# A change to a kernel

A Trainium2 kernel in raw Bass. Each change is traced through the code before it is run; then its result is given, and at the end why.

## The inputs

From the reference program:

~~~python
kernel_name = 'mk_early_fusion_embed_d1_tok_img1024_r4_e29e15'
~~~

The reference program's inputs, by name, type and shape:

~~~text
x: float32 [32, 3, 96, 96]
x_txt: int32 [32, 77]
L0_tok_W: float32 [256, 768]
L0_tok_b: float32 [256]
L0_tok_cls_token: float32 [1, 1, 256]
L0_tok_pos_enc: float32 [1, 37, 256]
L0_txt_tok_emb: float32 [50257, 256]
L0_txt_pos_emb: float32 [5000, 256]
L0_txt_W_in: float32 [4, 1024, 256]
L0_txt_conv_w: float32 [4, 512, 1, 4]
L0_txt_conv_b: float32 [4, 512]
L0_txt_W_B: float32 [4, 64, 512]
L0_txt_W_C: float32 [4, 512, 64]
L0_txt_D_vec: float32 [4, 512]
L0_txt_W_out: float32 [4, 256, 512]
L0_txt_ln_g: float32 [4, 256]
L0_txt_ln_b: float32 [4, 256]
L0_attn_wqk: float32 [256, 128]
L0_attn_bqk: float32 [128]
L0_attn_gamma: float32 [2, 128]
L0_attn_beta: float32 [2, 128]
L0_attn_wv: float32 [256, 256]
L0_attn_bv: float32 [256]
L0_attn_rel_bias: float32 [32]
L0_ffn_w_router: float32 [8, 256]
L0_ffn_w_gate: float32 [8, 512, 256]
L0_ffn_w_up: float32 [8, 512, 256]
L0_ffn_w_down: float32 [8, 256, 512]
L0_ffn_ln_gamma: float32 [256]
L0_ffn_ln_beta: float32 [256]
~~~

## The kernel

This version passes the check below. Parts that the changes do not touch are left out, as marked.

~~~python
from contextlib import ExitStack
import concourse.bass as bass
from concourse import mybir
F32 = mybir.dt.float32
F32R = mybir.dt.float32r
I32 = mybir.dt.int32
U32 = mybir.dt.uint32
ACT = mybir.ActivationFunctionType
ALU = mybir.AluOpType
AX = mybir.AxisListType.X
P = 128
BATCH, TXT, PATCHES = 32, 77, 36
SEQ = 1 + PATCHES + TXT
D = 256
DC = D // P
IN_CH = 768
INNER, STATE, LAYERS = 512, 64, 4
FC = INNER // P
GB = 4
GROUPS = BATCH // GB
GT = GB * TXT
TILE_ROWS = (104, 104, 100)
TILE_AT = (0, 104, 208)
TR = TILE_ROWS[0]
NT = len(TILE_ROWS)
# ... lines 26 to 31 left out
GS = GB * SEQ
EXPERTS, FFN = 8, 512
TOKENS = BATCH * SEQ
REGION = TOKENS + P + (-TOKENS) % P
FULL_BLOCKS = 2 * TOKENS // P
BLOCKS = FULL_BLOCKS + EXPERTS - 1
BLOCKS += BLOCKS % 2
SPARE = BLOCKS - FULL_BLOCKS
XROWS = EXPERTS * REGION + SPARE * P
YROWS = 2 * TOKENS + (EXPERTS + SPARE) * P
ROW = D + 2
BIAS_CUT = SEQ // 3
COUNT_STEPS = -(-TOKENS // P)
EPS = 1e-5
# ... lines 46 to 62 left out
W_CB = W_CONV + LAYERS * FC * 4
W_D = W_CB + LAYERS * FC
W_LN = W_D + LAYERS * FC
# ... lines 66 to 68 left out
class Chain:
    def __init__(self, eng, sem, per, iteration):
        self.eng, self.sem, self.base, self.n, self.per = eng, sem, iteration * per, 0, per
    def inc(self, instruction):
        instruction.then_inc(self.sem, 1)
        self.n += 1
        assert self.n <= self.per
        return self.n
    def wait(self, n):
        self.eng.wait_ge(self.sem, self.base + n)
    def done(self):
        assert self.n == self.per, self.n
def wait(eng, sem, value):
    if not (isinstance(value, int) and value <= 0):
        eng.wait_ge(sem, value)
def settled(eng, sem):
    eng.sem_inc(sem, 1)
def text_steps(eng, body, before_last=None):
# ... lines 87 to 99 left out
def group_steps(eng, body, pairs):
    body(0, 0)
    body(1, 1)
    with eng.Fori(1, pairs + 1) as pair:
        for k in range(2):
            body(pair * 2 + k, k)
    for g in range(2 * pairs + 2, GROUPS + 2):
        body(g, g % 2)
def has(g):
    return not isinstance(g, int) or 0 <= g < GROUPS
def build(nc, patches, patches_tail, tokens, tok_w, tok_b, cls, pos_enc, tok_emb, pos_emb, w_in, w_b, w_c, w_out,
          small, ln_gb, wqk, wv, bv, rel_bias, w_gate, w_up, w_down, ffn_gb, consts, out):
    ctx = ExitStack()
    with ctx:
        def sb(name, shape, dt=F32):
            return ctx.enter_context(nc.sbuf_tensor(name, shape, dt))
        def sem(name):
            return ctx.enter_context(nc.semaphore(name))
        seq = nc.dram_tensor("seq", (TOKENS, D), F32, kind="Internal").ap()
        xrows = nc.dram_tensor("xrows", (XROWS, ROW), F32, kind="Internal").ap()
        yrows = nc.dram_tensor("yrows", (YROWS, D), F32, kind="Internal").ap()
# ... lines 121 to 130 left out
        minus_half = sb("minus_half", [P, GB])
# ... lines 132 to 134 left out
        dest_i = sb("dest_i", [P, 2], I32)
# ... lines 136 to 145 left out
        def part(arena, cols, shape=None, rows=P):
            v = arena[0:rows, at[0]:at[0] + cols]
            at[0] += cols
            assert at[0] <= arena.shape[1], (at[0], arena.shape)
            return v
        at = [0]
        arena_b = sb("arena_b", [P, 10240])
        at[0] = 0
# ... lines 154 to 170 left out
        with ExitStack() as text_memory:
# ... lines 172 to 179 left out
            xt_hi = text_sb("xt_hi", [P, DC, BATCH * TXT], F32R)
            xt_lo = text_sb("xt_lo", [P, DC, BATCH * TXT], F32R)
# ... lines 182 to 194 left out
        FFN_COLS = DC * EXPERTS * FFN * 2 + FC * EXPERTS * D + 2 * D
        BEFORE_HALVES = TEXT_COLS + 2 * DC * BATCH * TXT + 2 * GT + 3 * INNER + 2 * FC * GT + W_COLS
        assert FFN_COLS <= BEFORE_HALVES
        arena_a = sb("arena_a", [P, BEFORE_HALVES])
        h_all = sb("h_all", [SEQ, BATCH, D])
        padbuf = sb("padbuf", [P, EXPERTS + SPARE, ROW])
        at[0] = 0
        wg_s = part(arena_a, DC * EXPERTS * FFN).rearrange("p (c n) -> p c n", c=DC)
        wu_s = part(arena_a, DC * EXPERTS * FFN).rearrange("p (c n) -> p c n", c=DC)
        wd_s = part(arena_a, FC * EXPERTS * D).rearrange("p (c n) -> p c n", c=FC)
        ffn_s = part(arena_a, 2 * D, rows=SEQ).rearrange("p (s d) -> p s d", s=2)
        m_t = part(arena_a, DC * GS).rearrange("p (c t) -> p c t", c=DC)
        H2 = 2 * W_COLS
        h_flat = h_all[:, :, :].rearrange("p b d -> p (b d)")
        at[0] = FC * GB * PADT
        tokw_s = part(arena_b, IN_CH // P * D).rearrange("p (c d) -> p c d", c=IN_CH // P)
        pat = [part(arena_b, IN_CH // P * PT).rearrange("p (c t) -> p c t", c=IN_CH // P) for _ in range(2)]
# ... lines 212 to 214 left out
        cls_s = h_flat[0:BATCH, H2 + 4 * D:H2 + 5 * D]
        pos0 = h_flat[0:BATCH, H2 + 5 * D:H2 + 6 * D]
        at[0] = 0
        a_n = part(arena_b, GB * D, rows=SEQ).rearrange("p (k d) -> p k d", k=GB)
        a_nt = part(arena_b, DC * GS).rearrange("p (c t) -> p c t", c=DC)
        a_qk = part(arena_b, GS)
        a_q = part(arena_b, GS)
        a_k = part(arena_b, GS)
        a_v = part(arena_b, GB * D, rows=SEQ).rearrange("p (k d) -> p k d", k=GB)
        a_arg = part(arena_b, GS, rows=SEQ)
        a_w = part(arena_b, GS, rows=SEQ)
        a_x = [[part(arena_b, GB * ROW, rows=SEQ).rearrange("p (k d) -> p k d", k=GB) for _ in range(2)]
               for _ in range(2)]
# ... lines 228 to 233 left out
        one = [part(arena_b, GB * 8, rows=SEQ).rearrange("p (k e) -> p k e", k=GB) for _ in range(2)]
        both = part(arena_b, GB * 8, rows=SEQ).rearrange("p (k e) -> p k e", k=GB)
        before = part(arena_b, GB * 8, rows=SEQ).rearrange("p (k e) -> p k e", k=GB)
        place = part(arena_b, GB * 8, rows=SEQ).rearrange("p (k e) -> p k e", k=GB)
        picked = [part(arena_b, GB * 8, rows=SEQ).rearrange("p (k e) -> p k e", k=GB) for _ in range(2)]
# ... lines 239 to 241 left out
        at[0] = 0
# ... lines 243 to 248 left out
        passed = part(arena_b, BLOCKS * EXPERTS).rearrange("p (j e) -> p j e", e=EXPERTS)
        shifts = part(arena_b, BLOCKS * EXPERTS).rearrange("p (j e) -> p j e", e=EXPERTS)
        expert_f = part(arena_b, BLOCKS)
        row_f = part(arena_b, BLOCKS)
        at[0] = 0
        x_g = [part(arena_b, ROW) for _ in range(2)]
        x_gt = [part(arena_b, DC * P).rearrange("p (c t) -> p c t", c=DC) for _ in range(2)]
        f_sg = part(arena_b, FFN)
        f_h = part(arena_b, FFN)
# ... lines 258 to 269 stand in the diff
        ld_text_rest = sem("ld_text_rest")
        ld_layer, split_hi, split_lo = sem("ld_layer"), sem("split_hi"), sem("split_lo")
        split_c_hi, split_c = sem("split_c_hi"), sem("split_c")
        xt_split = sem("xt_split")
# ... lines 274 to 299 left out
        dve_passed, pool_passed, sp_passed, act_passed = (
            sem("dve_passed"), sem("pool_passed"), sem("sp_passed"), sem("act_passed"))
# ... lines 302 to 311 left out
        x_sent = [sem(f"x_sent{k}") for k in range(2)]
        cnt_mm, tb, tbl_ready, pad_ready, pad_sent, spare_sent = (
            sem("cnt_mm"), sem("tb"), sem("tbl_ready"), sem("pad_ready"), sem("pad_sent"), sem("spare_sent"))
        x_in = [sem(f"x_in{k}") for k in range(2)]
# ... lines 316 to 323 stand in the diff
        SML = lambda at_, *_: sml[:, at_:at_ + 1]
        seq_b = seq.rearrange("(b s) d -> b s d", s=SEQ)
        def conv_w(layer, c, tap):
            return SML(W_CONV + (layer * FC + c) * 4 + tap)
        def group_rows(tile, g):
            return tile[:, bass.ds(g * (NT * D), NT * D)].rearrange("p (j d) -> p j d", j=NT)
# ... lines 330 to 335 stand in the diff
            while t < TILE_AT[j] + TILE_ROWS[j]:
                b, p = divmod(t, TXT)
                m = min(TXT - p, TILE_AT[j] + TILE_ROWS[j] - t)
                pieces.append((j, t - TILE_AT[j], m, b, p))
# ... lines 340 to 342 left out
        def load_layer(eng, layer):
            for dst, src in ((w_raw[:, 0:WIN_COLS].rearrange("p (c n) -> p c n", c=DC), w_in[:, layer]),
                             (w_raw[:, WIN_COLS:].rearrange("p (c n) -> p c n", c=FC), w_out[:, layer]),
                             (wc_raw[0:STATE, :], w_c[:, layer]), (wc_raw[STATE:P, :], w_c[:, layer])):
                eng.dma_start(dst, src).then_inc(ld_layer, 16)
        SPLITS = GROUPS - 2
        SPLIT_COLS = W_COLS // SPLITS
        assert SPLIT_COLS * SPLITS == W_COLS
        def split_part(g):
            return bass.ds(g * SPLIT_COLS - 2 * SPLIT_COLS, SPLIT_COLS)
        def in_half(half, layer, d, cut):
            return half[layer % 2][:, d * 2 * INNER + cut.start:d * 2 * INNER + cut.stop]
        def out_half(half, layer, c):
# ... lines 356 to 361 stand in the diff
            for k in range(2):
                sp.dma_start(pat[k][:, :, :], patches[k]).then_inc(ld_pat[k], 16)
            sp.dma_start(cst[:, :], consts).then_inc(ld_cst, 16)
            sp.dma_start(sml[:, :], small).then_inc(ld_cst, 16)
            def store_patches(i, k, seqs=PT_SEQS):
                sp.wait_ge(pat_ready, i + 1)
                for q in range(seqs):
                    sp.dma_start(seq_b[bass.ds(i * PT_SEQS + q, 1), 1:1 + PATCHES, :].rearrange("b s d -> (b s) d"),
                                 pat_out[k][q * PATCHES:(q + 1) * PATCHES, :]).then_inc(seq_stored[k], 16)
            with sp.Fori(0, PT_FULL // 2 - 1) as pair:
                for k in range(2):
                    i = pair * 2 + k
                    sp.wait_ge(pat_mm, i + 1)
                    sp.dma_start(pat[k][:, :, :], patches[bass.ds(i + 2, 1)].rearrange("a p c t -> (a p) c t"))\
# ... lines 376 to 392 left out
            def store_text(g):
                sp.wait_ge(x_kept, g + (LAYERS * GROUPS + 1))
                settled(sp, sp_passed)
                rows = group_rows(xtok, g)
                for j, r0, m, b, p in pieces:
                    sp.dma_start(seq_b[bass.ds(g * GB + b, 1), 1 + PATCHES + p:1 + PATCHES + p + m, :]
                                 .rearrange("b s d -> (b s) d"), rows[r0:r0 + m, j, :]).then_inc(seq_stored[2], 16)
            def load_fused(g):
                sp.wait_ge(seq_stored[2], g * (16 * PIECES) + 16 * PIECES)
                settled(sp, sp_passed)
                wait(sp, ld_h, g * 16)
                settled(sp, sp_passed)
                sp.dma_start(h_all[:, bass.ds(g * GB, GB), :],
                             seq_b[bass.ds(g * GB, GB)].rearrange("b s d -> s b d")).then_inc(ld_h, 16)
            store_text(0)
            load_fused(0)
            with sp.Fori(1, GROUPS // 2) as g:
                store_text(g)
                load_fused(g)
            with sp.Fori(GROUPS // 2, GROUPS) as g:
                store_text(g)
            sp.wait_ge(seq_stored[2], 16 * PIECES * GROUPS)
            with sp.Fori(GROUPS // 2, GROUPS) as g:
                load_fused(g)
            sp.dma_start(ffn_s, ffn_gb.partition_broadcast(SEQ)).then_inc(ld_late, 16)
            for dst, src in ((wg_s, w_gate), (wu_s, w_up), (wd_s, w_down)):
                sp.dma_start(dst, src).then_inc(ld_ffn, 16)
# ... lines 420 to 425 stand in the diff
                sp.dma_start(xrows[bass.ds(row, P), :], padbuf[:, e, :]).then_inc(pad_sent, 16)
            sp.wait_ge(pad_sent, 16 * EXPERTS)
            sp.wait_ge(spare_sent, 16)
            for k in range(2):
                sp.wait_ge(x_sent[k], 16 * 2 * GB * (GROUPS // 2))
            sp.wait_ge(tbl_ready, 2)
            def load_block(j, k):
                row = sp.value_load(row_i[0:1, bass.ds(j, 1)], min_val=0, max_val=XROWS - P)
                sp.dma_start(x_g[k], xrows[bass.ds(row, P), :]).then_inc(x_in[k], 16)
            load_block(0, 0)
            load_block(1, 1)
            with sp.Fori(1, BLOCKS // 2) as pair:
                for k in range(2):
                    j = pair * 2 + k
# ... lines 440 to 454 stand in the diff
            act.dma_start(tokens_s[:, :], tokens).then_inc(ld_toks, 16)
            act.dma_start(tokb, tok_b.partition_broadcast(PT)).then_inc(ld_pos, 16)
            for q in range(PT_SEQS):
                act.dma_start(posb[q * PATCHES:(q + 1) * PATCHES, :], pos_enc[1:1 + PATCHES, :]).then_inc(ld_pos, 16)
            act.dma_start(cls_s, cls.partition_broadcast(BATCH)).then_inc(ld_pos, 16)
            act.dma_start(pos0, pos_enc[0].partition_broadcast(BATCH)).then_inc(ld_pos, 16)
# ... lines 461 to 471 left out
            def xt_copy(t, g, layer, d):
                act.wait_ge(pe_t, t * 2 + (d + 1))
                wait(act, xt_split, t * 2 + (d - 1))
                hi = xt_hi[:, d, bass.ds(g * GT, GT)]
# ... lines 476 to 478 left out
                else:
                    gain, bias = (SML(W_LN + (layer * DC + d) * 2 + k) for k in range(2))
                    act.activation(x_full[d], bank[7][:, 0:GT], ACT.Identity, bias=bias, scale=gain)
                    act.activation(hi, bank[7][:, 0:GT], ACT.Identity, bias=bias, scale=gain).then_inc(act_xt, 1)
# ... lines 483 to 493 left out
            with act.Fori(1, GROUPS // 2) as g:
# ... lines 495 to 498 left out
            with act.Fori(GROUPS // 2, GROUPS) as g:
# ... lines 500 to 505 left out
            def text_step(layer, g):
# ... lines 507 to 510 left out
                if layer < LAYERS:
                    for c in range(FC):
# ... lines 513 to 516 left out
                        act.activation(acc[:, c, :], bank[c][:, 0:GT], ACT.Identity,
                                       bias=SML(W_CB + layer * FC + c), scale=conv_w(layer, c, 3)).then_inc(act_x, 1)
                if layer < LAYERS - 1 and not isinstance(g, int):
                    split_weights(layer + 1, split_part(g))
                if 0 <= lb < LAYERS:
                    act.wait_ge(pe_b, sb_ + 1)
                    wait(act, dve_scan, sb_)
                    act.activation(bu, bank[4][:, 0:GT], ACT.Copy, scale=0.05).then_inc(act_b, 1)
# ... lines 525 to 543 left out
                if layer < LAYERS:
                    for c in range(FC):
                        act.wait_ge(dve_conv, s * 12 + (9 + c))
                        if not isinstance(s, int) or s > 0:
# ... lines 548 to 557 left out
            def attn_step(g, k):
                if has(g):
                    for d in range(DC):
                        act.wait_ge(a_tr, g * 2 + (d + 1))
                        wait(act, a_vm, g * 2)
                        act.activation(a_nt[:, d, :], bank[d][:, 0:GS], ACT.Copy).then_inc(a_trc, 1)
                if has(g - 2):
                    for d in range(DC):
                        act.wait_ge(m_tr, (g - 2) * 2 + (d + 1))
                        wait(act, m_lm, g - 2)
                        act.activation(m_t[:, d, :], bank[(6, 0)[d]][:, 0:GS], ACT.Copy).then_inc(m_trc, 1)
                if has(g - 1):
# ... lines 570 to 572 left out
                if has(g):
                    act.wait_ge(a_qkm, g + 1)
                    wait(act, a_qkd, g)
                    act.activation(a_qk, bank[2][:, 0:GS], ACT.Silu, bias=SML(W_QK)).then_inc(a_qks, 1)
                    act.wait_ge(a_qks, g + 1)
                    wait(act, a_sm, g)
                    act.activation(a_q, a_qk, ACT.Identity, bias=SML(W_QK + 3), scale=SML(W_QK + 1))
                    act.activation(a_k, a_qk, ACT.Identity, bias=SML(W_QK + 4), scale=SML(W_QK + 2))\
                        .then_inc(a_qkd, 1)
                if has(g - 2):
                    act.wait_ge(m_norm, g - 1)
                    act.activation(a_x[k][1][:, :, 0:D], a_x[k][0][:, :, 0:D], ACT.Copy).then_inc(m_row2, 1)
                if has(g):
                    gate_values(g, 0)
                if has(g - 2):
                    act.wait_ge(m_gap, g - 1)
                    act.activation(gap_tanh, gap, ACT.Tanh, scale=0.5).then_inc(m_wt, 1)
                if has(g):
                    gate_values(g, 1)
            group_steps(act, attn_step, GROUPS // 2 - 2)
# ... lines 593 to 601 left out
            def back_half(j, k):
                act.wait_ge(f_dm, j + 1)
                wait(act, y_sent[k], (j - k) * 8)
                act.wait_ge(f_dest, j + 1)
                act.activation(f_y[k], bank[4 + k][:, 0:D], ACT.Copy, scale=row_wt[:, k:k + 1]).then_inc(f_yc, 1)
# ... lines 607 to 614 left out
            expert_step(1, 1)
            expert_step(2, 0)
            with act.Fori(1, BLOCKS // 2 - 1) as pair:
                expert_step(pair * 2 + 1, 1)
                expert_step(pair * 2 + 2, 0)
# ... lines 620 to 639 stand in the diff
            for g in range(GROUPS):
                wait(pool, emb_ready[g % 2], g // 2 * (16 * NT))
                for j in range(NT):
                    m = TILE_ROWS[j]
                    pool.indirect_dma_start(group_rows(xtok, g)[0:m, j, :], None, tok_emb,
                                            bass.IndirectOffsetOnAxis(ap=tokens_s[0:m, g * NT + j:g * NT + j + 1], axis=0))\
# ... lines 646 to 653 left out
            pool.memset(minus_half[:, :], -0.5).then_inc(zeroed, 1)
# ... lines 655 to 673 left out
            def finish_rows(lt, gt, layer, g):
                s = lt * GROUPS + gt
                pool.wait_ge(dve_stats, s + 1)
                settled(pool, pool_passed)
                pool.tensor_scalar(rstd[:, 1, :], mv[:, :, 1], EPS, None, ALU.add).then_inc(pool_var, 1)
                pool.wait_ge(pool_var, s + 1)
                pool.tensor_tensor(rstd[:, 0, :], rstd[:, 1, :], minus_half[0:TR, 0:NT], ALU.pow).then_inc(pool_rstd, 1)
                if layer < LAYERS - 1 and not isinstance(g, int):
                    split_weights(layer + 1, split_part(g), g + ((layer + 1) * SPLITS - 1))
                pool.wait_ge(dve_n, (s + GROUPS) * NT + NT)
                gain = gb_s[:, lt, 0:1, :].broadcast_to([TR, NT, D])
                bias = gb_s[:, lt, 1:2, :].broadcast_to([TR, NT, D])
                pool.tensor_tensor(ng, n, gain, ALU.mult).then_inc(pool_ng, 1)
                pool.wait_ge(pool_ng, s + 1)
                pool.tensor_tensor(group_rows(xtok, gt), ng, bias, ALU.add).then_inc(x_kept, 1)
                if lt < LAYERS - 1:
                    t = s + GROUPS
                    for d in range(DC):
                        pool.wait_ge(act_xt, t * 2 + (d + 1))
                        cols = bass.ds(gt * GT, GT)
                        pool.tensor_tensor(xt_lo[:, d, cols], x_full[d], xt_hi[:, d, cols].bitcast(F32), ALU.subtract)\
                            .then_inc(xt_split, 1)
            def rsqrt(mv_, rs, stats_sem, count, chain, rstd_sem):
                pool.wait_ge(stats_sem, count)
                settled(pool, pool_passed)
                v = chain.inc(pool.tensor_scalar(rs[:, 1, :], mv_[:, :, 1], EPS, None, ALU.add))
                chain.wait(v)
                pool.tensor_tensor(rs[:, 0, :], rs[:, 1, :], minus_half[0:SEQ, 0:GB], ALU.pow).then_inc(rstd_sem, 1)
            def norm_ahead(g):
                rsqrt(a_mv, a_rs, a_stats, g + 1, Chain(pool, a_var, 1, g), a_rstd)
            text_steps(pool, text_step, lambda: norm_ahead(0))
            def attn_step(g, k):
                if isinstance(g, int) and g == 0:
                    pool.wait_ge(x_kept, (LAYERS + 1) * GROUPS)
                    pool.memset(padbuf[:, :, :], 0.0).then_inc(pad_zero, 1)
                if has(g - 1):
                    rsqrt(m_mv, m_rs, m_stats, g, Chain(pool, m_var, 1, g - 1), m_rstd)
                if has(g + 2):
                    norm_ahead(g + 2)
                if has(g - 2):
                    pool.wait_ge(m_row2, g - 1)
                    pool.wait_ge(m_slot, g - 1)
                    for r in range(2):
                        for b in range(GB):
                            settled(pool, pool_passed)
                            pool.indirect_dma_start(xrows, bass.IndirectOffsetOnAxis(ap=slot_i[k][:, r, b:b + 1], axis=0),
                                                    a_x[k][r][:, b, :], None).then_inc(x_sent[k], 16)
            norm_ahead(1)
            group_steps(pool, attn_step, GROUPS // 2 - 2)
            def send(j, k):
# ... lines 724 to 757 stand in the diff
                pe.wait_ge(ld_pat[k], turn_ * 16 + 16)
                wait(pe, pat_ready, i - 1)
                for c in range(IN_CH // P):
                    mm = pe.matmul(bank[k][0:m, 0:D], pat[k][:, c, 0:m], tokw_s[:, c, :], start=(c == 0),
                                   stop=(c == IN_CH // P - 1))
# ... lines 763 to 779 left out
            with pe.Fori(2, PT_FULL // 2) as pair:
                for k in range(2):
                    turn_embedding(pair * 2 + (k - 2))
                    patch_tile(pair * 2 + k, k, PT, pair)
# ... lines 784 to 795 left out
            def text_step(layer, g):
# ... lines 797 to 801 left out
                if layer < LAYERS and isinstance(g, int) and g == 0:
                    pe.wait_ge(split_lo, (layer + 1) * SPLITS)
                if layer == 1 and isinstance(g, int) and g == 0:
                    pe.wait_ge(ld_text_rest, 32)
                def in_product(l, group, c, out_):
                    pairs = [(w, x, d) for d in range(DC) for w, x in ((w_hi, xt_hi), (w_lo, xt_hi), (w_hi, xt_lo))]
                    for i, (w, x, d) in enumerate(pairs):
                        mm = pe.matmul(out_, in_half(w, l, d, slice(c * P, (c + 1) * P)), x[:, d, bass.ds(group * GT, GT)],
# ... lines 810 to 830 left out
                def input_chunk(c):
                    wait(pe, *((dve_c, (s - 1) * 4), (act_g, (s - 2) * 4 + 3), (act_g, (s - 1) * 4),
                               (dve_c, (s - 2) * 4 + 2))[c])
                    if isinstance(s, int) and s == 1:
# ... lines 835 to 1013 left out
        def _(dve):
            dve.wait_ge(ld_pos, 16 * (3 + PT_SEQS))
            dve.tensor_tensor(posb, posb, tokb, ALU.add).then_inc(posb_ready, 1)
            dve.tensor_tensor(cls_s, cls_s, pos0, ALU.add).then_inc(cls_ready, 1)
            dve.wait_ge(posb_ready, 1)
            def patch_tile(i, k, m, turn_):
                dve.wait_ge(pat_mm, i + 1)
                wait(dve, seq_stored[k], turn_ * (16 * PT_SEQS))
                dve.tensor_tensor(pat_out[k][0:m, :], bank[k][0:m, 0:D], posb[0:m, :], ALU.add).then_inc(pat_ready, 1)
            def embed(g, k, turn_):
# ... lines 1024 to 1027 left out
                for (p, j), count in zip(cuts, (2, 1)):
                    dve.tensor_tensor(n[p, j, :], rows[p, j, :], pos_s[p, j, :], ALU.add).then_inc(dve_n, count)
# ... lines 1030 to 1083 left out
            def text_step(layer, g):
# ... lines 1085 to 1114 left out
                if 0 <= lt < LAYERS:
# ... lines 1116 to 1119 left out
                    for j in range(NT):
                        m = TILE_ROWS[j]
                        dve.tensor_scalar(n[0:m, j, :], z[0:m, j, :], mv[0:m, j, 0:1], rstd[0:m, 0, j:j + 1],
                                          ALU.subtract, ALU.mult).then_inc(dve_n, 1)
                if late:
                    dve.wait_ge(act_b, sb_ + 1)
                    wait(dve, act_hs, sb_)
                    dve.tensor_tensor_scan(hs, decay, bu, 0.0, ALU.mult, ALU.add).then_inc(dve_scan, 1)
# ... lines 1128 to 1136 left out
                if late:
                    for c in range(FC):
                        dve.wait_ge(pe_c, sb_ * 4 + (c + 1))
                        dve.wait_ge(pe_b, sb_ + 1)
                        dve.scalar_tensor_tensor(u[:, c, :], u[:, c, :], SML(W_D + lb * FC + c),
                                                 bank[(2, 3, 4, 0)[c]][:, 0:GT], ALU.mult, ALU.add).then_inc(dve_c, 1)
                    for c in range(FC):
                        dve.wait_ge(dve_c, sb_ * 4 + (c + 1))
                        dve.wait_ge(act_g, sb_ * 4 + (c + 1))
                        dve.tensor_tensor(u[:, c, :], u[:, c, :], sg[:, c, :], ALU.mult).then_inc(dve_gated, 1)
# ... lines 1147 to 1151 left out
            def taps(layer, s, which, first, chunks=range(FC)):
                v = first
                for tap in which:
                    for c in chunks:
# ... lines 1156 to 1160 left out
                        dve.scalar_tensor_tensor(a, xin[:, c, :, tap:tap + TXT], conv_w(layer, c, tap), a,
                                                 ALU.mult, ALU.add).then_inc(dve_conv, 1)
                        v += 1
            rows_of = lambda g: h_all[:, bass.ds(g * GB, GB), :]
            def norm_stats(src, st, mv_, chain, stats_sem):
                for b in range(GB):
                    settled(dve, dve_passed)
                    v = chain.inc(dve.bn_stats(st[:, b, :], src[:, b, :]))
                for b in range(GB):
                    chain.wait(v - GB + 1 + b)
                    settled(dve, dve_passed)
                    i = dve.bn_aggr(mv_[:, b, :], st[:, b, :])
                i.then_inc(stats_sem, 1)
# ... lines 1174 to 1186 left out
            wide = lambda t: t.unsqueeze(1).broadcast_to([SEQ, GB, SEQ])
            def scale_scores(g):
# ... lines 1189 to 1191 left out
                dve.scalar_tensor_tensor(v3(a_arg), v3(bank[4][0:SEQ, 0:GS]), 1.0 / (SEQ * LAP_STD), wide(bias_t[:, :]),
                                         ALU.mult, ALU.add).then_inc(a_rec, 1)
                dve.wait_ge(a_rec, g * 3 + 1)
                dve.tensor_scalar(a_arg, a_arg, TINY, None, ALU.add).then_inc(a_sa, 1)
# ... lines 1196 to 1198 left out
                dve.tensor_tensor(v3(a_rc), v3(a_rc), wide(causal), ALU.mult).then_inc(a_rec, 1)
            def weigh(g):
                dve.wait_ge(a_er, g + 1)
                dve.wait_ge(a_rec, g * 3 + 3)
                dve.tensor_tensor(a_w, a_w, a_rc, ALU.mult).then_inc(a_at, 1)
            def add_attended(g, half):
                dve.wait_ge(a_om, g * 2 + (half + 1))
                two = rows_of(g)[:, 2 * half:2 * half + 2, :]
                dve.tensor_tensor(two, bank[(5, 2)[half]][0:SEQ, :].rearrange("p (k d) -> p k d", k=2), two, ALU.add)\
                    .then_inc(a_h2, 1)
            def routed_stats(g):
                dve.wait_ge(a_h2, g * 2 + 2)
                norm_stats(rows_of(g), m_st, m_mv, Chain(dve, m_bn, 4, g), m_stats)
            def routed_norm(g, k):
# ... lines 1213 to 1216 left out
                for b in range(GB):
                    i = dve.tensor_scalar(a_x[k][0][:, b, 0:D], h[:, b, :], m_mv[:, b, 0:1], m_rs[:, 0, b:b + 1],
                                          ALU.subtract, ALU.mult)
                i.then_inc(m_norm, 1)
            def choose(g, chain):
                dve.wait_ge(m_lm, g + 1)
                v = chain.inc(dve.tensor_copy(lg, bank[7][0:SEQ, 0:GB * 8].rearrange("p (k e) -> p k e", k=GB)))
                chain.wait(v)
                for b in range(GB):
                    settled(dve, dve_passed)
                    v = chain.inc(dve.max(top[:, b, :], lg[:, b, :]))
                for b in range(GB):
                    chain.wait(v - GB + 1 + b)
                    settled(dve, dve_passed)
                    vi = chain.inc(dve.max_index(idx_u[:, b, :], top[:, b, :], lg[:, b, :]))
# ... lines 1232 to 1234 left out
                v = chain.inc(dve.tensor_copy(idx_f, idx_u[:, :, :]))
                chain.wait(v)
                numbers = expert_no.unsqueeze(1).broadcast_to([SEQ, GB, 8])
                for r in range(2):
                    v = chain.inc(dve.tensor_tensor(one[r], idx_f[:, :, r:r + 1].broadcast_to([SEQ, GB, 8]), numbers,
                                                    ALU.is_equal))
                chain.wait(v)
                v = chain.inc(dve.tensor_tensor(both, one[0], one[1], ALU.add))
                v2 = chain.inc(dve.tensor_copy(before[:, 0, :], base_m[:, :]))
                for b in range(1, GB):
                    chain.wait(v2)
                    v2 = chain.inc(dve.tensor_tensor(before[:, b, :], before[:, b - 1, :], both[:, b - 1, :], ALU.add))
                chain.wait(v2)
                dve.tensor_tensor(base_m[:, :], before[:, GB - 1, :], both[:, GB - 1, :], ALU.add).then_inc(m_both, 1)
                return chain
            def place_rows(g, k, chain):
                dve.wait_ge(m_rk, g + 1)
                v = chain.inc(dve.tensor_tensor(place, bank[7][0:SEQ, 0:GB * 8].rearrange("p (k e) -> p k e", k=GB),
                                                cst[0:SEQ, C_BASE:C_BASE + 8].unsqueeze(1).broadcast_to([SEQ, GB, 8]),
                                                ALU.add))
                chain.wait(v)
                for r in range(2):
                    v = chain.inc(dve.tensor_tensor(picked[r], place, one[r], ALU.mult))
                for r in range(2):
                    chain.wait(v - 1 + r)
                    v3_ = chain.inc(dve.tensor_reduce(slot_f[:, r, :], picked[r], AX, ALU.add))
                chain.wait(v3_)
# ... lines 1262 to 1268 stand in the diff
                i.then_inc(m_slot, 1)
                chain.done()
            def attn_step(g, k):
                if isinstance(g, int) and g == 1:
                    bias_part(2)
                if has(g - 1):
                    scale_scores(g - 1)
                    weigh(g - 1)
                if has(g + 1):
                    norm_ahead(g + 1)
                chain = Chain(dve, m_seq, 22, g - 2)
                if has(g - 2):
                    choose(g - 2, chain)
                if has(g - 1):
# ... lines 1283 to 1285 left out
                if has(g - 2):
                    place_rows(g - 2, k, chain)
                if has(g + 2):
                    norm_ahead_stats(g + 2)
                if isinstance(g, int) and g == 1:
                    dve.wait_ge(pad_zero, 1)
                    dve.tensor_copy(padbuf[:, :, D], cst[:, C_PADDEST:C_PADDEST + EXPERTS + SPARE])\
                        .then_inc(pad_ready, 1)
                    dve.wait_ge(x_kept, (LAYERS + 1) * GROUPS)
                if has(g - 1):
# ... lines 1296 to 1298 left out
            group_steps(dve, attn_step, GROUPS // 2 - 2)
            c = Chain(dve, tb, 13, 0)
            dve.wait_ge(cnt_mm, 1)
            v = c.inc(dve.tensor_copy(cnt, bank[7][:, 0:EXPERTS]))
            c.wait(v)
            v = c.inc(dve.tensor_tensor(padrow_f[0:1, :], cnt[0:1, :], cst[0:1, C_BASE:C_BASE + EXPERTS], ALU.add))
            v2 = c.inc(dve.tensor_tensor(steps_b, cnt.unsqueeze(2).broadcast_to([P, EXPERTS, COUNT_STEPS]),
                                         cst[:, C_STEPS:C_STEPS + COUNT_STEPS].unsqueeze(1)
                                         .broadcast_to([P, EXPERTS, COUNT_STEPS]), ALU.is_gt))
# ... lines 1308 to 1310 left out
            v = c.inc(dve.tensor_reduce(ntile, steps_b, AX, ALU.add))
            c.wait(v)
            v = c.inc(dve.tensor_tensor_scan(ends, cst[:, C_ONE:C_ONE + EXPERTS], ntile, 0.0, ALU.mult, ALU.add))
            v = c.inc(dve.tensor_scalar(delta, ntile, -float(P), float(REGION), ALU.mult, ALU.add))
            c.wait(v)
            v = c.inc(dve.tensor_scalar(delta[:, EXPERTS - 1:], ends[:, EXPERTS - 2:EXPERTS - 1], float(P),
                                        float(REGION - FULL_BLOCKS * P), ALU.mult, ALU.add))
            v2 = c.inc(dve.tensor_tensor(passed, cst[:, C_BLOCK:C_BLOCK + BLOCKS].unsqueeze(2)
                                         .broadcast_to([P, BLOCKS, EXPERTS]),
                                         ends.unsqueeze(1).broadcast_to([P, BLOCKS, EXPERTS]), ALU.is_ge))
            c.wait(v2)
            v = c.inc(dve.tensor_tensor(shifts, passed, delta.unsqueeze(1).broadcast_to([P, BLOCKS, EXPERTS]), ALU.mult))
            v2 = c.inc(dve.tensor_reduce(expert_f, passed, AX, ALU.add))
            c.wait(v)
            v = c.inc(dve.tensor_reduce(row_f, shifts, AX, ALU.add))
            c.wait(v)
            v = c.inc(dve.scalar_tensor_tensor(row_f, cst[:, C_BLOCK:C_BLOCK + BLOCKS], float(P), row_f, ALU.mult, ALU.add))
            v2 = c.inc(dve.tensor_scalar(expert_f, expert_f, float(EXPERTS - 1), None, ALU.min))
# ... lines 1329 to 1333 left out
            def hidden(j, k):
# ... lines 1335 to 1337 left out
                dve.tensor_tensor(f_h, bank[1][:, :], f_sg, ALU.mult).then_inc(f_hh, 1)
            def destinations(j, k):
                dve.wait_ge(f_tr, j + 1)
                wait(dve, f_yc, j - 1)
                wait(dve, y_sent[k], (j - k) * 8)
                dve.tensor_copy(row_wt[:, k:k + 1], x_g[k][:, D + 1:D + 2])
                dve.tensor_copy(dest_i[:, k:k + 1], x_g[k][:, D:D + 1]).then_inc(f_dest, 1)
# ... lines 1345 to 1350 left out
                destinations(j, j)
                hidden_turned(j, j)
            with dve.Fori(1, BLOCKS // 2) as pair:
                for k in range(2):
# ... lines 1355 to 1376 stand in the diff
    c = np.zeros((P, CONSTS), np.float32)
    p = np.arange(P)[:, None]
    i = np.arange(P)[None, :]
    c[:, C_ID:C_ID + P] = p == i
# ... lines 1381 to 1389 left out
    k = np.arange(EXPERTS + SPARE)
    c[:, C_PADDEST:C_PADDEST + EXPERTS + SPARE] = 2 * TOKENS + k * P + p
    c[:, C_TOK:C_TOK + BATCH] = 2 * (np.arange(BATCH) * SEQ + p)
    c[:, C_STEPS:C_STEPS + COUNT_STEPS] = P * np.arange(COUNT_STEPS)
    c[:, C_BLOCK:C_BLOCK + BLOCKS] = np.arange(BLOCKS)
    c[:, C_B32:C_B32 + 32] = np.arange(32)
    return c
def kernel(**inputs):
# ... lines 1398 to 1401 left out
    rows = lambda w, chunks: w.reshape(chunks, P, -1).transpose(1, 0, 2)
    x = a["x"].reshape(BATCH, 3, 6, 16, 6, 16).transpose(1, 3, 5, 0, 2, 4).reshape(IN_CH // P, P, BATCH * PATCHES)
# ... lines 1404 to 1406 left out
    toks = a["x_txt"].reshape(GROUPS, GT)
    tokens = np.zeros((TR, GROUPS * NT), np.int32)
    for j, (t, m) in enumerate(zip(TILE_AT, TILE_ROWS)):
        tokens[:m, j::NT] = toks[:, t:t + m].T
# ... lines 1411 to 1439 left out
    aps.append(nc.dram_tensor("out_0", (BATCH, SEQ, D), F32, kind="ExternalOutput").ap())
# ... lines 1441 to 1443 left out
~~~

## The check

Each version is built for the chip and then run in the instruction-level simulator with its race detector on. The run must end, and the outputs must be finite and agree with the reference within bounds. A version can fail by a data race, a semaphore race, a deadlock, NaN or inf, wrong values, a read of memory that it has not written, or a refusal by the build. The simulator fills memory that was never written with NaN and refuses most reads of bytes that still belong to an earlier tile. The race detector takes semaphore waits and drains, with what follows from them, as order. Queue order serves between TensorE's matmuls and transposes, except in the row-tile case below; on another engine it does not order a compute instruction's write after an earlier compute instruction's read, whatever the distance. It also counts as data races, when nothing orders them, two engines on one PSUM bank and 32-partition quadrant, reads included; two matmuls from different row tiles of one tiling mode into one bank and quadrant; and two Pool instructions in which different Q7 cores both read or both write the same 16 partitions, the cores being counted from each operand's start partition. A wait on an engine's compute instruction covers its earlier compute instructions. Most reads of SBUF or PSUM bytes last written under another tensor's name are refused, padding included.

## Change 1, to the kernel above

~~~diff
--- before.py
+++ after.py
@@ -258,12 +258,13 @@
         f_ht = [part(arena_b, FFN).rearrange("p (c t) -> p c t", c=FC) for _ in range(2)]
         f_y = [part(arena_b, D) for _ in range(2)]
         at[0] = 0
-        y12 = [part(arena_a, GB * 2 * D, rows=SEQ).rearrange("p (k d) -> p k d", k=GB) for _ in range(2)]
-        y_sum = [part(arena_a, GB * D, rows=SEQ).rearrange("p (k d) -> p k d", k=GB) for _ in range(2)]
-        y_n = [part(arena_a, GB * D, rows=SEQ).rearrange("p (k d) -> p k d", k=GB) for _ in range(2)]
-        y_st = part(arena_a, GB * 6, rows=SEQ).rearrange("p (k s) -> p k s", k=GB)
-        y_mv = [part(arena_a, GB * 2, rows=SEQ).rearrange("p (k s) -> p k s", k=GB) for _ in range(2)]
-        y_rs = [part(arena_a, GB * 4, rows=SEQ).rearrange("p (s k) -> p s k", s=4) for _ in range(2)]
+        y_rows = [part(arena_a, GB * D, rows=SEQ).rearrange("p (k d) -> p k d", k=GB) for _ in range(GROUPS)]
+        y_n = [t[:, :, 0:D] for t in y_rows]
+        assert at[0] <= (DC * FFN * 2 + FC * D) * EXPERTS
+        at[0] = 2 * ROW + 2 * DC * P + 2 * FFN + 2 * FFN + 2 * D
+        y_st = part(arena_b, GB * 6, rows=SEQ).rearrange("p (k s) -> p k s", k=GB)
+        y_mv = [part(arena_b, GB * 2, rows=SEQ).rearrange("p (k s) -> p k s", k=GB) for _ in range(GROUPS)]
+        y_rs = [part(arena_b, GB * 4, rows=SEQ).rearrange("p (s k) -> p s k", s=4) for _ in range(GROUPS)]
         bank = [ctx.enter_context(nc.psum_tensor(f"bank{k}", [P, 512], F32)) for k in range(8)]
         ld_cst = sem("ld_cst")
         ld_text = sem("ld_text")
@@ -316,8 +317,8 @@
         f_tr, f_trc, f_gm, f_um, f_silu, f_hh = sem("f_tr"), sem("f_trc"), sem("f_gm"), sem("f_um"), sem("f_silu"), sem("f_hh")
         f_hm, f_htc, f_dm, f_yc, f_dest = sem("f_hm"), sem("f_htc"), sem("f_dm"), sem("f_yc"), sem("f_dest")
         y_sent = [sem(f"y_sent{k}") for k in range(2)]
-        h2b = sem("h2b")
-        y_in = [sem(f"y_in{k}") for k in range(2)]
+        h2b, blanked = sem("h2b"), sem("blanked")
+        y_in = [sem(f"y_in{g}") for g in range(GROUPS)]
         y_summed, y_bn, y_stats, y_var, y_rstd, y_normed, y_gained, y_done, out_sent = (
             sem("y_summed"), sem("y_bn"), sem("y_stats"), sem("y_var"), sem("y_rstd"), sem("y_normed"),
             sem("y_gained"), sem("y_done"), sem("out_sent"))
@@ -330,6 +331,7 @@
         N_STEPS = LAYERS * GROUPS
         ZEROED = 8
         ALL_T = 2 * N_STEPS
+        BLANKS = [(k, min(k + EXPERTS + SPARE, BATCH)) for k in range(0, BATCH, EXPERTS + SPARE)]
         pieces = []
         for j in range(NT):
             t = TILE_AT[j]
@@ -356,6 +358,15 @@
             return half[layer % 2][:, WIN_COLS + c * D:WIN_COLS + (c + 1) * D]
         OUT_BANKS = (5, 6, 4)
         block = ctx.enter_context(nc.Block())
+        def load_rows(eng, groups):
+            for k in range(2):
+                eng.wait_ge(y_sent[k], 16 * (BLOCKS // 2))
+            for g in groups:
+                eng.dma_start(y_rows[g], yrows[g * GS:(g + 1) * GS].rearrange("(b s) d -> s b d", s=SEQ)).then_inc(y_in[g], 16)
+        def store_rows(eng, g):
+            eng.wait_ge(y_done, g + 1)
+            eng.dma_start(out[g * GB:(g + 1) * GB].rearrange("b s d -> s b d"), h_all[:, g * GB:(g + 1) * GB, :])\
+                .then_inc(out_sent, 16)
         @block.sync
         def _(sp):
             sp.dma_start(tokw_s[:, :, :], tok_w).then_inc(ld_tokw, 16)
@@ -420,6 +431,9 @@
             sp.wait_ge(pad_ready, 1)
             sp.dma_start(xrows[EXPERTS * REGION:XROWS, :].rearrange("(k p) d -> p k d", p=P),
                          padbuf[:, EXPERTS:EXPERTS + SPARE, :]).then_inc(spare_sent, 16)
+            blank = yrows[0:TOKENS].rearrange("(p k) d -> p k d", p=SEQ)
+            for k0, k1 in BLANKS:
+                sp.dma_start(blank[:, k0:k1, :], padbuf[0:SEQ, 0:k1 - k0, 0:D]).then_inc(blanked, 16)
             sp.wait_ge(pad_ready, 2)
             for e in range(EXPERTS):
                 row = sp.value_load(padrow_i[0:1, e:e + 1], min_val=e * REGION, max_val=e * REGION + TOKENS)
@@ -440,15 +454,9 @@
                     sp.wait_ge(f_tr, j - 1)
                     sp.wait_ge(f_dest, j - 1)
                     load_block(j, k)
-            for k in range(2):
-                sp.wait_ge(y_sent[k], 16 * (BLOCKS // 2))
-            def final_step(g, k):
-                if has(g):
-                    wait(sp, y_summed, g - 1)
-                    settled(sp, sp_passed)
-                    sp.dma_start(y12[k], yrows[bass.ds(g * (2 * GS), 2 * GS)]
-                                 .rearrange("(b s r) d -> s b (r d)", s=SEQ, r=2)).then_inc(y_in[k], 16)
-            group_steps(sp, final_step, GROUPS // 2 - 1)
+            load_rows(sp, range(0, GROUPS, 2))
+            for g in range(0, GROUPS, 2):
+                store_rows(sp, g)
             sp.wait_ge(out_sent, 16 * GROUPS)
         @block.scalar
         def _(act):
@@ -620,20 +628,16 @@
             gate(BLOCKS - 1)
             back_half(BLOCKS - 2, 0)
             back_half(BLOCKS - 1, 1)
-            def final_step(g, k):
-                if has(g - 2):
-                    act.wait_ge(y_done, g - 1)
-                    settled(act, act_passed)
-                    act.dma_start(out[bass.ds(g * GB - 2 * GB, GB)].rearrange("b s d -> s b d"),
-                                  h_all[:, bass.ds(g * GB - 2 * GB, GB), :]).then_inc(out_sent, 16)
-                if has(g):
-                    act.wait_ge(y_rstd, g + 1)
-                    wait(act, y_done, g - 1)
-                    for b in range(GB):
-                        i = act.activation(y_n[k][:, b, :], y_sum[k][:, b, :], ACT.Identity, bias=y_rs[k][:, 3, b:b + 1],
-                                           scale=y_rs[k][:, 0, b:b + 1])
-                    i.then_inc(y_normed, 1)
-            group_steps(act, final_step, GROUPS // 2 - 1)
+            load_rows(act, range(1, GROUPS, 2))
+            for g in range(GROUPS):
+                act.wait_ge(y_rstd, g + 1)
+                for b in range(GB):
+                    i = act.activation(y_n[g][:, b, :], y_n[g][:, b, :], ACT.Identity, bias=y_rs[g][:, 3, b:b + 1],
+                                       scale=y_rs[g][:, 0, b:b + 1])
+                i.then_inc(y_normed, 1)
+                if g % 2 == 1 and g >= 3:
+                    store_rows(act, g - 2)
+            store_rows(act, GROUPS - 1)
         @block.gpsimd
         def _(pool):
             pool.wait_ge(ld_toks, 16)
@@ -724,34 +728,34 @@
                 pool.wait_ge(f_yc, j + 1)
                 pool.wait_ge(f_dest, j + 1)
                 settled(pool, pool_passed)
-                pool.indirect_dma_start(yrows, bass.IndirectOffsetOnAxis(ap=dest_i[:, k:k + 1], axis=0), f_y[k], None)\
-                    .then_inc(y_sent[k], 16)
+                pool.indirect_dma_start(yrows, bass.IndirectOffsetOnAxis(ap=dest_i[:, k:k + 1], axis=0), f_y[k], None,
+                                        compute_op=ALU.add).then_inc(y_sent[k], 16)
+            def add_bias(b):
+                one_h = h_all[:, bass.ds(b, 1), :]
+                pool.tensor_tensor(one_h, one_h, ffn_s[:, 1:2, :], ALU.add).then_inc(h2b, 1)
             assert BLOCKS // 2 == BATCH
             pool.wait_ge(ld_late, 16)
-            with pool.Fori(0, BATCH) as pair:
-                for k in range(2):
-                    send(pair * 2 + k, k)
-                one_h = h_all[:, bass.ds(pair, 1), :]
-                pool.tensor_tensor(one_h, one_h, ffn_s[:, 1:2, :], ALU.add).then_inc(h2b, 1)
-            def final_step(g, k):
-                if has(g):
-                    pool.wait_ge(y_stats, g + 1)
-                    settled(pool, pool_passed)
-                    chain, rs = Chain(pool, y_var, 3, g), y_rs[k]
-                    v = chain.inc(pool.tensor_scalar(rs[:, 1, :], y_mv[k][:, :, 1], EPS, None, ALU.add))
-                    chain.wait(v)
-                    v = chain.inc(pool.tensor_tensor(rs[:, 0, :], rs[:, 1, :], minus_half[0:SEQ, 0:GB], ALU.pow))
-                    chain.wait(v)
-                    v = chain.inc(pool.tensor_tensor(rs[:, 2, :], rs[:, 0, :], y_mv[k][:, :, 0], ALU.mult))
-                    chain.wait(v)
-                    settled(pool, pool_passed)
-                    pool.tensor_scalar(rs[:, 3, :], rs[:, 2, :], -1.0, None, ALU.mult).then_inc(y_rstd, 1)
-                if has(g - 1):
-                    pool.wait_ge(y_normed, g)
-                    n_ = y_n[1 - k]
-                    pool.tensor_tensor(n_, n_, ffn_s[0:SEQ, 0:1, :].broadcast_to([SEQ, GB, D]), ALU.mult)\
-                        .then_inc(y_gained, 1)
-            group_steps(pool, final_step, GROUPS // 2 - 1)
+            pool.wait_ge(blanked, 16 * len(BLANKS))
+            send(0, 0)
+            pool.wait_ge(y_sent[0], 16)
+            send(1, 1)
+            add_bias(0)
+            with pool.Fori(1, BATCH) as pair:
+                pool.wait_ge(y_sent[1], pair * 16)
+                send(pair * 2, 0)
+                pool.wait_ge(y_sent[0], pair * 16 + 16)
+                send(pair * 2 + 1, 1)
+                add_bias(pair)
+            for g in range(GROUPS):
+                pool.wait_ge(y_stats, g + 1)
+                rs = y_rs[g]
+                pool.tensor_scalar(rs[:, 1, :], y_mv[g][:, :, 1], EPS, None, ALU.add).then_inc(y_var, 1)
+                pool.wait_ge(y_var, 3 * g + 1)
+                pool.tensor_tensor(rs[:, 0, :], rs[:, 1, :], minus_half[0:SEQ, 0:GB], ALU.pow).then_inc(y_var, 1)
+                pool.wait_ge(y_var, 3 * g + 2)
+                pool.tensor_tensor(rs[:, 2, :], rs[:, 0, :], y_mv[g][:, :, 0], ALU.mult).then_inc(y_var, 1)
+                pool.wait_ge(y_var, 3 * g + 3)
+                pool.tensor_scalar(rs[:, 3, :], rs[:, 2, :], -1.0, None, ALU.mult).then_inc(y_rstd, 1)
         @block.tensor
         def _(pe):
             def patch_tile(i, k, m, turn_):
@@ -1262,7 +1266,7 @@
                 dve.tensor_copy(slot_i[k][:, :, :], slot_f)
                 toks = cst[0:SEQ, bass.ds(g * GB + C_TOK, GB)]
                 for r in range(2):
-                    dve.tensor_scalar(a_x[k][r][:, :, D], toks, float(r), None, ALU.add)
+                    dve.tensor_scalar(a_x[k][r][:, :, D], toks, 0.5, None, ALU.mult)
                 dve.wait_ge(m_wt, g + 1)
                 for r in range(2):
                     i = dve.tensor_scalar(a_x[k][r][:, :, D + 1], gap_tanh, 0.5 - r, 0.5, ALU.mult, ALU.add)
@@ -1355,22 +1359,22 @@
                     hidden(pair * 2 + k, k)
                     destinations(pair * 2 + k, k)
                     hidden_turned(pair * 2 + k, k)
-            def final_step(g, k):
-                if has(g):
-                    if isinstance(g, int):
-                        dve.wait_ge(y_in[k], 16 * (g // 2 + 1))
-                    else:
-                        dve.wait_ge(y_in[k], (g - k) * 8 + 16)
-                    wait(dve, y_normed, g - 1)
-                    dve.tensor_tensor(y_sum[k], y12[k][:, :, 0:D], y12[k][:, :, D:2 * D], ALU.add).then_inc(y_summed, 1)
-                    dve.wait_ge(y_summed, g + 1)
-                    norm_stats(y_sum[k], y_st, y_mv[k], Chain(dve, y_bn, 4, g), y_stats)
-                if has(g - 2):
-                    dve.wait_ge(y_gained, g - 1)
-                    rows = h_all[:, bass.ds(g * GB - 2 * GB, GB), :]
-                    dve.tensor_tensor(rows, rows, y_n[k], ALU.add).then_inc(y_done, 1)
+            def row_gain(g):
+                dve.wait_ge(y_normed, g + 1)
+                dve.tensor_tensor(y_n[g], y_n[g], ffn_s[0:SEQ, 0:1, :].broadcast_to([SEQ, GB, D]), ALU.mult)\
+                    .then_inc(y_gained, 1)
+                dve.wait_ge(y_gained, g + 1)
+                rows = h_all[:, g * GB:(g + 1) * GB, :]
+                dve.tensor_tensor(rows, rows, y_n[g], ALU.add).then_inc(y_done, 1)
             dve.wait_ge(h2b, BATCH)
-            group_steps(dve, final_step, GROUPS // 2 - 1)
+            for g in range(GROUPS):
+                dve.wait_ge(y_in[g], 16)
+                wait(dve, y_stats, g)
+                norm_stats(y_n[g], y_st, y_mv[g], Chain(dve, y_bn, 4, g), y_stats)
+                if g >= 2:
+                    row_gain(g - 2)
+            row_gain(GROUPS - 2)
+            row_gain(GROUPS - 1)
 def constants():
     import math
     import numpy as np
~~~

### Trace

1. Hunks in order.
   - y12/y_sum/y_n become eight y_rows tiles in arena_a; y_st, y_mv and y_rs move to arena_b.
   - Semaphore `blanked` is new; y_in grows from 2 to 8.
   - BLANKS is added.
   - Helpers load_rows and store_rows are added.
   - sp: DMAs blank yrows from padbuf; its final loop loads and stores even groups.
   - act: loads odd groups, normalises in place, stores odd groups.
   - pool: the indirect scatter to yrows gains `compute_op=ALU.add`, serialised by y_sent waits; the final loop is unrolled and the gain is moved off pool.
   - dve: column D of a_x becomes toks * 0.5; the final loop now does stats, gain and sum.

2. Space. GB*D = 1024 and GROUPS = 8, so y_rows fills arena_a columns 0 to 8192, which is exactly wg_s (DC*EXPERTS*FFN = 8192). The assert bound is (2*512*2 + 4*256)*8 = 24576, where ffn_s starts, so ffn_s survives. In arena_b the start is 516 + 512 + 1024 + 1024 + 512 = 3588, matching x_g, x_gt, f_sg, f_h, f_ht and f_y. The additions are 24 + 64 + 128, ending at 3804 of 10240. Both areas fit, and no new tensor name is created.

3. Can the y_rows load overwrite wg_s while PE reads it? `eng.wait_ge(y_sent[k], 16 * (BLOCKS // 2))` waits for both parities. Each send follows `pool.wait_ge(f_yc, j + 1)`, and back_half follows f_dm. BLOCKS is 57 + 7 = 64, so the value is 512 per semaphore, after the last block's down product. The gate products come earlier on PE. This overlay is ordered.

4. Token numbering. C_TOK holds 2*(b*SEQ + p), and `toks, 0.5, None, ALU.mult` gives b*SEQ + p, below 3648. Both choices of a token now name one row. Within one scatter, the Trainium skill's DMA page says duplicate indices lose addends. A block belongs to one expert, and a token's two experts differ, so token rows are distinct inside a block. Pad rows carry `2 * TOKENS + k * P + p`, distinct by p. Duplicates arise only across blocks.

5. Are cross-block accumulates ordered? send(0,0); then `pool.wait_ge(y_sent[0], 16)`; send(1,1). At pair = 1 the waits are y_sent[1] >= 16 before send(2), then y_sent[0] >= 32 before send(3). At pair = 16 they are 256 and 272; at pair = 31 they are 496 and 512. Every send waits for the full increment of the preceding one, as the DMA page demands for accumulation. Each semaphore has only one DMA in flight, so no mixed count arises. Pool issue is the software path, which that page requires for accumulate.

6. Who writes the bytes that the accumulates read first? The Trainium skill's DMA page says that an accumulate reads its destination and writes it later. `blank = yrows[0:TOKENS]` covers rows 0 to 3647. SPARE = 64 - 57 = 7, so EXPERTS + SPARE = 15 and BLANKS is (0,15), (15,30), (30,32): 32 rows for each of 114 partitions, all 3648 rows. The source padbuf columns 0:D are zero: `pool.memset(padbuf[:, :, :], 0.0).then_inc(pad_zero, 1)`, then dve waits pad_zero and raises pad_ready, on which sp waits. Pool waits `blanked, 16 * len(BLANKS)` = 48, the sum of all three. Token rows are therefore initialised and ordered.

7. Do pad rows reach the scatter too? padbuf column D is copied from C_PADDEST, whose constant line is still `2 * TOKENS + k * P + p`. That is 7296 + k*128 + p, rows 7296 to 9215 of yrows. Those padbuf rows are DMAed into xrows after each expert's count, and the spare tiles go to the end of xrows. Load_block brings them to x_g, destinations copies column D into dest_i, and send scatters with add. 64 blocks of 128 are 8192 rows, of which 7296 are routed tokens; 896 rows must be padding on any routing. Each goes to a row in 7296..9215.

8. Has anything written rows 7296..9215 before? The printed writers of yrows are the blank DMAs (0..3647) and the scatters. Under the former plain write the scatter was the first write and read nothing. Now the first access to a pad row is the read half of an accumulate, on memory that the simulator has filled with NaN. Zero plus that is NaN in the row. load_rows reads only rows g*456 to g*456 + 455, at most 3647, so outputs would not see the NaN; but the check counts the read of unwritten memory itself.

9. Final-phase synchronisation.
   - dve waits y_in[g] >= 16, one DMA per semaphore.
   - y_st reuse is held by `wait(dve, y_stats, g)`, covering the last bn_aggr of group g-1.
   - Pool waits y_stats g+1, then y_var 3g+1, 3g+2 and 3g+3, then raises y_rstd: three y_var increments per group, consistent.
   - act waits y_rstd g+1 and rewrites y_n[g] in place, behind dve's reads through y_stats.
   - row_gain waits y_normed, then y_gained, then adds to h_all. ffn_s reaches dve through ld_late, pool and h2b.

   The `settled` increments are gone from pool's final loop; the printed code shows no ordering that relied on their counter.

10. Could the final phase deadlock? At act g = 3, store_rows(act, 1) waits y_done >= 2, which dve gives at its trip 3 through row_gain(1), needing y_normed 2, already raised. At g = 7 group 5 is stored, then 7. dve's norm_stats need no act step from the same trip. sp stores 0, 2, 4, 6, and `out_sent` totals 8*16 = 128. No cycle. In the expert loop, act's back_half waits y_sent (j-k)*8 for sends that are already issuable, and sp issues the blanks before blocks are loaded, so that part closes also.

11. Operand legality. Pool touches only SBUF; its tensor operands start at partition 0, so the Q7 cores agree on partitions. y_rows loads are [114, 4, 256] on both sides. Semaphores grow by seven; the total cannot be formed from the printed lines.

12. Weighing. Ordering, counts and space close. The remaining fault is the accumulate onto pad rows 7296 and above, which no printed line initialises and which at least 896 scattered rows must hit on every schedule. The expected failure is a read of never-written memory at the first block holding padding. The residual doubt is whether the simulator objects to an accumulate's read of its DRAM destination, since the NaN never reaches an output.

Verdict before the run: it reads memory that it has not written, or goes out of bounds (chance of passing: 40 in 100).

### Result

The version passed the check. It also gave the right result on a Trainium2 chip.

## Why change 1 passed

A near version failed with a data race:

~~~text
RaceCondition: Single-core race (core 0)
WRITE(arena_b) without proper synchronization with prior op READ(arena_b) which is DVE instruction #1921, but this WRITE is only synchronized with DVE instructions through #1920.
Prior Instruction I-9020 : DVE BNStatsAggregate out=[dt.float32@arena_b_set+3612:[[10240, 114], [1, 2]]] in=[dt.float32@arena_b_set+3588:[[10240, 114], [1, 6]]] 
Current Instruction I-9032 : DVE BNStats out=[dt.float32@arena_b_set+3588:[[10240, 114], [1, 6]]] in=[dt.float32@arena_a_set+1024:[[27784, 114], [1, 256]]]  update:S[y_bn]++1
~~~

From that version to this one:

~~~diff
--- before.py
+++ after.py
@@ -1370,4 +1370,5 @@
             for g in range(GROUPS):
                 dve.wait_ge(y_in[g], 16)
+                wait(dve, y_stats, g)
                 norm_stats(y_n[g], y_st, y_mv[g], Chain(dve, y_bn, 4, g), y_stats)
                 if g >= 2:
~~~

The easiest place to break is the single buffer `y_st`, at column 3588 of arena_b, which every group reuses. In `norm_stats` the chain waits cover the `bn_stats` writes, while the `bn_aggr` reads are signalled only by `y_stats` on the last one. The next group's `bn_stats` overwrites `y_st`. The check states the rule: on an engine other than TensorE, queue order does not order a compute instruction's write after an earlier compute instruction's read.

The near version lacks only `wait(dve, y_stats, g)`. Its message names BNStatsAggregate I-9020, reading +3588 and writing +3612 (`y_mv[0]`, since 3588 + 24 = 3612), against BNStats I-9032 writing +3588 from arena_a+1024, which is `y_rows[1]`. So group 1 overwrites group 0's statistics. The line waits for `y_stats` to reach 1, and that wait covers the earlier aggregates.

Group 2 would be exposed as well (not run). From group 3 on, the `y_gained` wait in `row_gain` covers the aggregates. The earlier kernel had `dve.wait_ge(y_summed, g + 1)` on a DVE sum issued after the previous aggregates; the change removed that sum.

The other risk, accumulation across blocks, is held by the alternating full-count `y_sent` waits and by the blanked rows 0 to 3647. The version also gave the right result on the chip.

The trace in hindsight. Steps 8 and 12 went wrong. Step 8 says "the check counts the read of unwritten memory itself", and so treats an accumulating DMA's read of its DRAM destination as a refused read. That was assumed: the check's text refuses reads of unwritten memory but does not say whether this read counts, and step 12 admitted the doubt yet still expected a read of never-written memory.

The run passed, so this accumulation into rows 7296 and up was not refused. Why is not shown; likely the simulator does not count that read. The rest of step 8 stands: no printed line initialises those rows, and at least 896 scattered rows land there. Steps 7 and 8 together showed why they are harmless to the result: `load_rows` reads rows up to 3647 only, and distinct destinations keep pad rows apart from token rows.

Step 9 closed the `y_st` hazard with the right line, but did not note that the removed `y_summed` wait had protected it before.

To carry over. When a change removes an instruction whose wait also covered earlier same-engine reads of a scratch buffer, check that the next write to that buffer still waits on the last reader. For scatters turned into accumulates, check separately that rows read back later were initialised and that overlapping accumulates are held by completion waits.
